# A change to a kernel

A Trainium2 kernel in Tile for eight cores. Each change is traced through the code before it is run; then its result is given, and at the end why.

## The inputs

From the reference program:

~~~python
kernel_name = 'mk_prb_d1_jaxref_r8_0d6f52'
_drawn_inputs = setup_float32
def setup_float32(seed: int=0):
    np.random.seed(seed)
    _w = jnp.asarray
    def _L0_attn_setup():
        import jax, jax.numpy as jnp
        import numpy as np
        DIM_IN, DIM_K, DIM_V, N_QUERY = (128, 128, 128, 8)
        def _kaiming_uniform(key, shape):
            fan_in = shape[-2] if len(shape) > 1 else shape[-1]
            gain = 1.0 / np.sqrt(3.0)
            bound = gain * np.sqrt(3.0 / fan_in)
            return jax.random.uniform(key, shape, jnp.float32, -bound, bound)
        key = jax.random.key(0)
        kx, kq, kk, kv, ko = jax.random.split(key, 5)
        x = jax.random.normal(kx, (4, 256, DIM_IN), dtype=jnp.float32)
        proj_q = _kaiming_uniform(kq, (N_QUERY, DIM_IN, DIM_K))
        proj_k = _kaiming_uniform(kk, (DIM_IN, DIM_K))
        proj_v = _kaiming_uniform(kv, (DIM_IN, DIM_V))
        proj_o = _kaiming_uniform(ko, (N_QUERY, DIM_IN, DIM_V))
        return {'x': x, 'proj_q': proj_q, 'proj_k': proj_k, 'proj_v': proj_v, 'proj_o': proj_o}
    _L0_attn_in = _L0_attn_setup()
    def _L0_ffn_setup():
        import jax, jax.numpy as jnp
        import numpy as np
        A, M, H = (4, 128, 128)
        E, N = (8, 512)
        key = jax.random.key(0)
        kx, k1, k2 = jax.random.split(key, 3)
        x = jax.random.normal(kx, (A, M, H), dtype=jnp.float32)
        w1 = jax.random.normal(k1, (E, H, N), dtype=jnp.float32) * 0.02
        w2 = jax.random.normal(k2, (E, N, H), dtype=jnp.float32) * 0.02
        return {'x': x, 'w1': w1, 'w2': w2}
    _L0_ffn_in = _L0_ffn_setup()
    _d = {'L0_attn_x': _L0_attn_in['x'], 'L0_attn_proj_q': _L0_attn_in['proj_q'], 'L0_attn_proj_k': _L0_attn_in['proj_k'], 'L0_attn_proj_v': _L0_attn_in['proj_v'], 'L0_attn_proj_o': _L0_attn_in['proj_o'], 'L0_ffn_w1': _L0_ffn_in['w1'], 'L0_ffn_w2': _L0_ffn_in['w2']}
    _x0 = _d['L0_attn_x']
    _d['L0_attn_x'] = jax.random.normal(jax.random.fold_in(jax.random.key(0), 1), (8, 1024, 128), dtype=_x0.dtype)
    del _x0
    return _d
def setup_float32(seed=0):
    import zlib
    import numpy as np
    out = dict(_drawn_inputs(seed))
    spreads = {}
    factors = {}
    for name, (base, spread) in spreads.items():
        noise = np.random.default_rng([zlib.crc32(name.encode()), seed]).standard_normal(out[name].shape)
        drawn = base * np.exp(spread * noise) if base else spread * noise
        out[name] = jnp.asarray(drawn.astype(out[name].dtype))
    for name, factor in factors.items():
        out[name] = (out[name] * factor).astype(out[name].dtype)
    return out
def setup_inputs():
    return {k: jnp.asarray(v).astype(jnp.bfloat16) for k, v in setup_float32(0).items()}
~~~

## The kernel

This version passes the check below.

~~~python
from contextlib import ExitStack
import concourse.bass as bass
from concourse import mybir
from concourse.libnrt import PhysicalAddress, get_dma_mask_from_physical, logical_to_physical_core_id
from concourse.masks import make_identity
BF = mybir.dt.bfloat16
F32 = mybir.dt.float32
ACT = mybir.ActivationFunctionType
ALU = mybir.AluOpType
ET = mybir.EngineType
CORES = ("core_a", "core_b", "hbm")
NH = 8
NB = 8
CB = 2
NC = NB // CB
CQ = CB * 128
GROUP = [list(range(8))]
def input_shard_spec():
    return {
        "L0_attn_x": (CORES, None, None),
        "L0_ffn_w1": (CORES, None, None),
        "L0_ffn_w2": (CORES, None, None),
    }
def kernel(tc, ins, outs):
    nc = tc.nc
    x = ins["L0_attn_x"][0].rearrange("(p j) d -> p j d", j=NB)
    wq, wk = ins["L0_attn_proj_q"], ins["L0_attn_proj_k"]
    wv, wo = ins["L0_attn_proj_v"], ins["L0_attn_proj_o"]
    w1, w2 = ins["L0_ffn_w1"][0], ins["L0_ffn_w2"][0]
    out = outs[0][:, :, :].rearrange("r (p j) d -> p r (j d)", j=NB)
    with ExitStack() as ctx:
        const = ctx.enter_context(tc.sbuf_pool(name="const", bufs=1))
        ptp = ctx.enter_context(tc.sbuf_pool(name="ptp", bufs=4))
        small = ctx.enter_context(tc.sbuf_pool(name="small", bufs=4))
        ring = ctx.enter_context(tc.psum_pool(name="ring", bufs=3))
        accp = ctx.enter_context(tc.psum_pool(name="accp", bufs=2))
        def ctile(shape, dt, name):
            return const.tile(shape, dt, name=name)
        xt = ctile([128, NB, 128], BF, "xt")
        wk_t = ctile([128, 128], BF, "wk_t")
        wv_t = ctile([128, 128], BF, "wv_t")
        wo_t = ctile([128, 4, 2, 128], BF, "wo_t")
        wq_t = ctile([128, NH, 128], BF, "wq_t")
        w1_t = ctile([128, 512], BF, "w1_t")
        w2_t = ctile([128, 4, 128], BF, "w2_t")
        wor = wo[:, :, :].rearrange("(a two) d v -> a (two d) v", two=2).rearrange("a (p e) v -> p a e v", e=2)
        wqr = wq[:, :, :].rearrange("h d k -> d h k")
        nc.sync.dma_start(out=xt[:, 0:4], in_=x[:, 0:4])
        nc.scalar.dma_start(out=xt[:, 4:8], in_=x[:, 4:8])
        nc.sync.dma_start(out=wo_t[:], in_=wor)
        nc.scalar.dma_start(out=wv_t[:], in_=wv[:, :])
        nc.scalar.preload_act_table_set("natural_log_exp_and_others")
        nc.sync.dma_start(out=wk_t[:], in_=wk[:, :])
        nc.sync.dma_start(out=wq_t[:, 0:2], in_=wqr[:, 0:2])
        nc.sync.dma_start(out=wq_t[:, 2:8], in_=wqr[:, 2:8])
        nc.sync.dma_start(out=w1_t[:], in_=w1[:, :])
        nc.sync.dma_start(out=w2_t[:], in_=w2[:, :].rearrange("(c n) h -> n c h", n=128))
        warm = ctile([128, 512], BF, "warm")
        nc.vector.memset(warm[:], 0.0)
        eps_t = ctile([128, 1], F32, "eps_t")
        nc.vector.memset(eps_t[:], 1e-5)
        ident = ctile([128, 128], BF, "ident")
        make_identity(nc, ident[:])
        qv = ctile([128, NB, NH, 258], BF, "qv")
        nc.gpsimd.memset(qv[:, :, :, 256:257], 1.0)
        mean_w = ctile([128, 1], BF, "mean_w")
        nc.vector.memset(mean_w[:], 1.0 / 512)
        xn = ctile([128, NB, 128], BF, "xn")
        xnT = ctile([128, NB, 128], BF, "xnT")
        xnTf = xnT[:].rearrange("p j t -> p (j t)")
        kT = ctile([128, NB, 128], BF, "kT")
        xbar = ctile([128, 1], BF, "xbar")
        nkbar = ctile([128, 1], F32, "nkbar")
        yacc = ctile([128, NB, 128], F32, "yacc")
        yout = ctile([128, NB, 128], BF, "yout")
        every = ctile([128, NC, 8, CQ], BF, "every")
        woT = ctile([128, 1152], BF, "woT")
        bw = ctile([128, NH, 128], BF, "bw")
        ge = ctile([128, 128], BF, "ge")
        gall = ctile([128, 8, 128], BF, "gall")
        g_t = ctile([128, 128], BF, "g_t")
        def slot(dt=F32):
            return ring.tile([128, 1024], dt, name="slot", tag="slot")
        def flat(ap):
            return ap.rearrange("p a b -> p (a b)")
        cc = ctx.enter_context(tc.collective(replica_groups=GROUP, shared_outs=[gall[:], every[:]], sems=1 + NC))
        ctx.enter_context(tc.manual_schedule(engines={ET.PE, ET.Activation, ET.DVE, ET.SP}))
        st = ctile([128, NB, 6], F32, "st")
        mv = ctile([128, NB, 2], F32, "mv")
        lnv = ctile([128, NB], F32, "lnv")
        rstd = ctile([128, NB], F32, "rstd")
        def stats(js):
            for j in js:
                nc.vector.bn_stats(st[:, j], xt[:, j])
        def aggr(js):
            for j in js:
                nc.vector.bn_aggr(mv[:, j], st[:, j])
            sl = slice(js[0], js[-1] + 1)
            nc.scalar.activation(lnv[:, sl], mv[:, sl, 1], ACT.Ln, bias=eps_t[:])
            nc.scalar.activation(rstd[:, sl], lnv[:, sl], ACT.Exp, scale=-0.5)
        def apply(js):
            for j in js:
                nc.vector.tensor_scalar(xn[:, j], xt[:, j], mv[:, j, 0:1], rstd[:, j:j + 1],
                                        ALU.subtract, ALU.mult)
        def transposes(u):
            xps[u] = slot(BF)
            for i in range(4):
                nc.tensor.transpose(xps[u][:, i * 128:(i + 1) * 128], xn[:, 4 * u + i], ident[:])
        def evac_transposes(u):
            nc.vector.tensor_copy(xnTf[:, u * 512:(u + 1) * 512], xps[u][:, 0:512])
        xps = {}
        def wo_transposes(u):
            ps = slot(BF)
            if u == 0:
                nc.tensor.transpose(ps[:, 0:128], wv_t[:], ident[:])
            for i in range(4):
                nc.tensor.transpose(ps[:, 128 + i * 128:256 + i * 128], wo_t[:, 2 * u + i // 2, i % 2], ident[:])
            if u == 0:
                nc.scalar.copy(woT[:, 0:640], ps[:, 0:640])
            else:
                nc.scalar.copy(woT[:, 640:1152], ps[:, 128:640])
        def bw_half(u):
            ps = slot()
            rhs = woT[:, 128 + u * 512:640 + u * 512].rearrange("v (a e p) -> v a p e", a=2, e=2)
            nc.tensor.matmul(ps[:, 0:512], woT[:, 0:128], rhs, start=True, stop=True)
            nc.scalar.copy(flat(bw[:, 4 * u:4 * u + 4]), ps[:, 0:512])
        ps = slot()
        for i in range(7):
            nc.tensor.matmul(ps[:, 0:512], warm[:, 0:128], warm[:], start=True, stop=True)
        stats(range(0, 4))
        aggr(range(0, 4))
        stats(range(4, 8))
        wo_transposes(0)
        apply(range(0, 4))
        bw_half(0)
        transposes(0)
        aggr(range(4, 8))
        evac_transposes(0)
        kps = accp.tile([128, 512], F32, name="acc", tag="acc")
        for j in range(4):
            nc.tensor.matmul(kps[:, 0:1], xn[:, j], mean_w[:], start=(j == 0), stop=(j == 3))
        nc.vector.tensor_copy(xbar[:], kps[:, 0:1])
        nc.tensor.matmul(kps[:, 1:2], wk_t[:], xbar[:], start=True, stop=True)
        nc.vector.tensor_scalar(nkbar[:], kps[:, 1:2], -1.0, None, ALU.mult)
        items = []
        def k_item(u):
            def fill(ps):
                if u == 1:
                    transposes(1)
                    evac_transposes(1)
                nc.tensor.matmul(ps[:, 0:512], wk_t[:], xnTf[:, u * 512:(u + 1) * 512], start=True, stop=True)
            def evac(ps):
                nc.scalar.activation(flat(kT[:, 4 * u:4 * u + 4]), ps[:, 0:512], ACT.Identity, bias=nkbar[:])
                if u == 0:
                    apply(range(4, 8))
            items.append((fill, evac, None))
        def p_item(h, u, eng):
            def fill(ps):
                nc.tensor.matmul(ps[:, 0:512], wq_t[:, h], xnTf[:, u * 512:(u + 1) * 512], start=True, stop=True)
                for i in range(4):
                    nc.tensor.matmul(ps[:, 512 + i * 128:640 + i * 128], xnT[:, 4 * u + i], bw[:, h],
                                     start=True, stop=True)
            def evac(ps):
                dst = qv[:, 4 * u:4 * u + 4, h, 0:256].rearrange("p j (t d) -> p t j d", t=2)
                src = ps[:].rearrange("p (t j d) -> p t j d", t=2, j=4)
                if eng == "a":
                    nc.scalar.copy(dst, src)
                else:
                    nc.vector.tensor_copy(dst, src)
            items.append((fill, evac, None))
        accs = {}
        def s_item(h, c, s):
            state = {}
            def fill(ps):
                for i in range(4):
                    nc.tensor.matmul(ps[:, i * CQ:(i + 1) * CQ], kT[:, s * 4 + i], qv[:, c * CB:(c + 1) * CB, h, 0:128],
                                     start=True, stop=True)
            def evac(ps):
                state["pt"] = pt = ptp.tile([128, 4, CQ], BF, name="pt", tag="pt")
                nc.scalar.activation(flat(pt[:]), ps[:], ACT.Exp)
            def post():
                pt = state["pt"]
                if s == 0:
                    accs[h, c] = accp.tile([128, 512], F32, name="acc", tag="acc")
                acc = accs[h, c]
                for i in range(4):
                    kb = s * 4 + i
                    for qb in range(CB):
                        nc.tensor.matmul(acc[:, qb * 129:(qb + 1) * 129], pt[:, i, qb * 128:(qb + 1) * 128],
                                         qv[:, kb, h, 128:257], start=(kb == 0 and qb == 0),
                                         stop=(kb == NB - 1 and qb == CB - 1), skip_group_check=True)
                if s == 1:
                    finish(h, c)
            items.append((fill, evac, post))
        def ffn_item():
            def fill(ps):
                for j in range(NB):
                    nc.tensor.matmul(ps[:, j * 128:(j + 1) * 128], xnT[:, j], g_t[:], start=True, stop=True)
            def evac(ps):
                nc.vector.tensor_tensor(flat(yacc[:, 0:CB]), ps[:, 0:CQ], flat(yacc[:, 0:CB]), ALU.add)
                nc.vector.tensor_tensor(flat(yacc[:, CB:NB]), ps[:, CQ:1024], flat(xt[:, CB:NB]), ALU.add)
            items.append((fill, evac, None))
        def finish(h, c):
            acc = accs.pop((h, c))
            rl = small.tile([128, CB], F32, name="rl", tag="rl")
            a = acc[:, 0:CB * 129].rearrange("p (j d) -> p j d", j=CB)
            nc.vector.reciprocal(rl[:], a[:, :, 128])
            for i in range(CB):
                b = c * CB + i
                prev = xt[:, b] if c == 0 and h == 0 else yacc[:, b]
                nc.vector.scalar_tensor_tensor(yout[:, b] if h == NH - 1 else yacc[:, b],
                                               a[:, i, 0:128], rl[:, i:i + 1], prev, ALU.mult, ALU.add)
            if h == NH - 1:
                gather(c)
        def ffn_weights():
            w1T = ctile([128, 4, 128], BF, "w1T")
            ps = slot(BF)
            for c in range(4):
                nc.tensor.transpose(ps[:, c * 128:(c + 1) * 128], w1_t[:, c * 128:(c + 1) * 128], ident[:])
            nc.vector.tensor_copy(flat(w1T[:]), ps[:, 0:512])
            def second():
                ps = slot()
                for c in range(4):
                    nc.tensor.matmul(ps[:, 0:128], w1T[:, c], w2_t[:, c], start=(c == 0), stop=(c == 3))
                nc.vector.tensor_copy(ge[:], ps[:, 0:128])
                inc = cc.remote_dma_broadcast_einops(gall[:], ge[:], remote_sem=cc.sems[0], repeat="R p f -> S p R f")
                cc.wait_inc(cc.sems[0], inc, acquire=[gall[:]])
                gs = ctile([128, 4, 128], F32, "gs")
                nc.gpsimd.tensor_tensor(gs[:], gall[:, 0:4], gall[:, 4:8], ALU.add)
                nc.gpsimd.tensor_tensor(gs[:, 0:2], gs[:, 0:2], gs[:, 2:4], ALU.add)
                nc.gpsimd.tensor_tensor(g_t[:], gs[:, 0], gs[:, 1], ALU.add)
            return second
        def gather(c):
            mine = flat(yout[:, c * CB:(c + 1) * CB])
            cols = slice(c * CQ, (c + 1) * CQ)
            nc.sync.dma_start(out=out[:, 0, cols], in_=mine)
            for arm in tc.SwitchCoreId([ET.Pool, ET.SP], n=256):
                rank = arm.logical % 8
                phys = [logical_to_physical_core_id(arm.logical - rank + r, arm.node_id_4) for r in range(8)]
                root = [p for p in range(128) if physical(p, arm.node_id_4) == arm.logical - rank][0]
                masks = {}
                for r in range(1, 8):
                    p = [p for p in range(128) if physical(p, arm.node_id_4) == arm.logical - rank + r][0]
                    masks[r] = get_dma_mask_from_physical(p, root)
                if rank == 0:
                    total = sum(bin(m).count("1") for m in masks.values())
                    cc.wait_inc(cc.sems[1 + c], total, acquire=[every[:, c]])
                    nc.sync.dma_start(out=out[:, 1:8, cols], in_=every[:, c, 1:8])
                else:
                    pa = PhysicalAddress.from_phys(root, node_id=arm.node_id_4)
                    cc.remote_dma(every[:, c, rank], mine, remote_sem=cc.sems[1 + c],
                                  pid=pa.pnc, routing_id=pa.rid, dma_engine_mask=masks[rank])
        def physical(p, node):
            from concourse.libnrt import physical_to_logical_core_id
            return physical_to_logical_core_id(p, node)
        k_item(0)
        p_item(0, 0, "a")
        p_item(1, 0, "v")
        p_item(2, 0, "a")
        k_item(1)
        s_item(0, 0, 0)
        p_item(0, 1, "v")
        s_item(0, 0, 1)
        p_item(1, 1, "v")
        for h in range(1, NH):
            s_item(h, 0, 0)
            if h + 2 < NH:
                p_item(h + 2, 0, "v")
            s_item(h, 0, 1)
            if h + 1 < NH:
                p_item(h + 1, 1, "a" if h % 2 else "v")
            if h == NH - 2:
                ffn_item()
        for c in range(1, NC):
            for h in range(NH):
                s_item(h, c, 0)
                s_item(h, c, 1)
        D = 2
        n = len(items)
        for i in range(n + D):
            if i < n:
                fill, evac, _ = items[i]
                ps = slot()
                fill(ps)
                evac(ps)
            if i >= D and items[i - D][2]:
                items[i - D][2]()
            if i == 2:
                wo_transposes(1)
            if i == 3:
                bw_half(1)
            if i == 10:
                second = ffn_weights()
            if i == 12:
                second()
~~~

## The check

Each version is built for the chip and then run in the instruction-level simulator with its race detector on. The run must end, and the outputs must be finite and agree with the reference within bounds. A version can fail by a data race, a semaphore race, a deadlock, NaN or inf, wrong values, a read of memory that it has not written, or a refusal by the build. The simulator fills memory that was never written with NaN and refuses most reads of bytes that still belong to an earlier tile. Tile gives a tile its slot at its first write; tiles of one tag take their slots in the order in which the code first writes them, while other ready work may be reordered; a deadlock over slots is found when the kernel is built.

## Change 1, to the kernel above

~~~diff
--- before.py
+++ after.py
@@ -14,6 +14,9 @@
 CB = 2
 NC = NB // CB
 CQ = CB * 128
+SHIFT = 50.0
+LIMIT = 110.0 ** 2
+AX = mybir.AxisListType.X
 GROUP = [list(range(8))]
 def input_shard_spec():
     return {
@@ -51,8 +54,8 @@
         nc.scalar.dma_start(out=wv_t[:], in_=wv[:, :])
         nc.scalar.preload_act_table_set("natural_log_exp_and_others")
         nc.sync.dma_start(out=wk_t[:], in_=wk[:, :])
-        nc.sync.dma_start(out=wq_t[:, 0:2], in_=wqr[:, 0:2])
-        nc.sync.dma_start(out=wq_t[:, 2:8], in_=wqr[:, 2:8])
+        nc.sync.dma_start(out=wq_t[:, 0:4], in_=wqr[:, 0:4])
+        nc.sync.dma_start(out=wq_t[:, 4:8], in_=wqr[:, 4:8])
         nc.sync.dma_start(out=w1_t[:], in_=w1[:, :])
         nc.sync.dma_start(out=w2_t[:], in_=w2[:, :].rearrange("(c n) h -> n c h", n=128))
         warm = ctile([128, 512], BF, "warm")
@@ -61,14 +64,21 @@
         nc.vector.memset(eps_t[:], 1e-5)
         ident = ctile([128, 128], BF, "ident")
         make_identity(nc, ident[:])
-        qv = ctile([128, NB, NH, 258], BF, "qv")
-        nc.gpsimd.memset(qv[:, :, :, 256:257], 1.0)
+        va = ctile([128, NB, NH, 130], BF, "va")
+        nc.gpsimd.memset(va[:, :, :, 128:129], 1.0)
+        ones = ctile([128, 1], BF, "ones")
+        nc.vector.memset(ones[:], 1.0)
         mean_w = ctile([128, 1], BF, "mean_w")
         nc.vector.memset(mean_w[:], 1.0 / 512)
         xn = ctile([128, NB, 128], BF, "xn")
         xnT = ctile([128, NB, 128], BF, "xnT")
         xnTf = xnT[:].rearrange("p j t -> p (j t)")
         kT = ctile([128, NB, 128], BF, "kT")
+        qT = ctile([128, NH, 1024], BF, "qT")
+        sq = ctile([128, NH, 1024], BF, "sq")
+        sqk = ctile([128, 1024], BF, "sqk")
+        alpha = ctile([128, 1], F32, "alpha")
+        good = ctile([128, 1], mybir.dt.int32, "good")
         xbar = ctile([128, 1], BF, "xbar")
         nkbar = ctile([128, 1], F32, "nkbar")
         yacc = ctile([128, NB, 128], F32, "yacc")
@@ -143,41 +153,72 @@
         nc.tensor.matmul(kps[:, 1:2], wk_t[:], xbar[:], start=True, stop=True)
         nc.vector.tensor_scalar(nkbar[:], kps[:, 1:2], -1.0, None, ALU.mult)
         items = []
-        def k_item(u):
+        def evac_to(eng, dst, src):
+            if eng == "a":
+                nc.scalar.copy(dst, src)
+            else:
+                nc.vector.tensor_copy(dst, src)
+        def keys(u):
+            ps = accp.tile([128, 512], F32, name="acc", tag="acc")
+            nc.tensor.matmul(ps[:], wk_t[:], xnTf[:, u * 512:(u + 1) * 512], start=True, stop=True)
+            nc.scalar.activation(flat(kT[:, 4 * u:4 * u + 4]), ps[:], ACT.Identity, bias=nkbar[:])
+        def q_first(u, eng):
+            ps = slot()
+            for i in range(4):
+                nc.tensor.matmul(ps[:, i * CQ:(i + 1) * CQ], wq_t[:, 4 * u + i], xnTf[:, 0:CQ], start=True, stop=True)
+            evac_to(eng, qT[:, 4 * u:4 * u + 4, 0:CQ], ps[:].rearrange("p (h q) -> p h q", h=4))
+        def q_item(h, eng):
             def fill(ps):
-                if u == 1:
-                    transposes(1)
-                    evac_transposes(1)
-                nc.tensor.matmul(ps[:, 0:512], wk_t[:], xnTf[:, u * 512:(u + 1) * 512], start=True, stop=True)
+                nc.tensor.matmul(ps[:, 0:512], wq_t[:, h], xnTf[:, CQ:CQ + 512], start=True, stop=True)
+                nc.tensor.matmul(ps[:, 512:768], wq_t[:, h], xnTf[:, CQ + 512:1024], start=True, stop=True)
             def evac(ps):
-                nc.scalar.activation(flat(kT[:, 4 * u:4 * u + 4]), ps[:, 0:512], ACT.Identity, bias=nkbar[:])
-                if u == 0:
-                    apply(range(4, 8))
+                evac_to(eng, qT[:, h, CQ:1024], ps[:, 0:768])
+                nc.gpsimd.tensor_tensor(sq[:, h, CQ:1024], qT[:, h, CQ:1024], qT[:, h, CQ:1024], ALU.mult)
             items.append((fill, evac, None))
-        def p_item(h, u, eng):
+        def v_item(j, eng):
             def fill(ps):
-                nc.tensor.matmul(ps[:, 0:512], wq_t[:, h], xnTf[:, u * 512:(u + 1) * 512], start=True, stop=True)
-                for i in range(4):
-                    nc.tensor.matmul(ps[:, 512 + i * 128:640 + i * 128], xnT[:, 4 * u + i], bw[:, h],
+                for u in range(2):
+                    nc.tensor.matmul(ps[:, u * 512:(u + 1) * 512], xnT[:, j], flat(bw[:, 4 * u:4 * u + 4]),
                                      start=True, stop=True)
             def evac(ps):
-                dst = qv[:, 4 * u:4 * u + 4, h, 0:256].rearrange("p j (t d) -> p t j d", t=2)
-                src = ps[:].rearrange("p (t j d) -> p t j d", t=2, j=4)
-                if eng == "a":
-                    nc.scalar.copy(dst, src)
-                else:
-                    nc.vector.tensor_copy(dst, src)
+                evac_to(eng, va[:, j, :, 0:128], ps[:].rearrange("p (h d) -> p h d", h=NH))
             items.append((fill, evac, None))
+        def run(item):
+            ps = slot()
+            item[0](ps)
+            item[1](ps)
+        nm = ctile([128, 2], BF, "nm")
+        nmax = ctile([128, 2, 2], F32, "nmax")
+        def bound(step, blocks, ps):
+            n = len(blocks)
+            for i, b in enumerate(blocks):
+                nc.tensor.matmul(ps[:, i:i + 1], b, ones[:], start=True, stop=True)
+            nk = 8 if step == 0 else 0
+            nc.vector.reduce_max(nm[:, 0:1], ps[:, nk:n], axis=AX)
+            if nk:
+                nc.vector.reduce_max(nm[:, 1:2], ps[:, 0:nk], axis=AX)
+            for k in range(2 if nk else 1):
+                nc.tensor.matmul(ps[:, 128 + k * 128:256 + k * 128], nm[:, k:k + 1].to_broadcast([128, 128]), ident[:],
+                                 start=True, stop=True)
+            m = 2 if nk else 1
+            nc.vector.reduce_max(nmax[:, step, 0:m], ps[:, 128:128 + m * 128].rearrange("p (k t) -> p k t", k=m),
+                                 axis=AX)
+            nc.vector.tensor_scalar(alpha[:] if nk else good[:], nmax[:, step, 0:1], nmax[:, 0, 1:2], LIMIT,
+                                    ALU.mult, ALU.is_le)
+            if not nk:
+                nc.vector.tensor_scalar(good[:], good[:], alpha[:], None, ALU.mult)
+        def square(dst, src):
+            nc.vector.tensor_tensor(dst, src, src, ALU.mult)
         accs = {}
         def s_item(h, c, s):
             state = {}
             def fill(ps):
                 for i in range(4):
-                    nc.tensor.matmul(ps[:, i * CQ:(i + 1) * CQ], kT[:, s * 4 + i], qv[:, c * CB:(c + 1) * CB, h, 0:128],
+                    nc.tensor.matmul(ps[:, i * CQ:(i + 1) * CQ], kT[:, s * 4 + i], qT[:, h, c * CQ:(c + 1) * CQ],
                                      start=True, stop=True)
             def evac(ps):
                 state["pt"] = pt = ptp.tile([128, 4, CQ], BF, name="pt", tag="pt")
-                nc.scalar.activation(flat(pt[:]), ps[:], ACT.Exp)
+                nc.scalar.activation(flat(pt[:]), ps[:], ACT.Exp, bias=-SHIFT, scale=alpha[:] if c == 0 else 1.0)
             def post():
                 pt = state["pt"]
                 if s == 0:
@@ -187,19 +228,51 @@
                     kb = s * 4 + i
                     for qb in range(CB):
                         nc.tensor.matmul(acc[:, qb * 129:(qb + 1) * 129], pt[:, i, qb * 128:(qb + 1) * 128],
-                                         qv[:, kb, h, 128:257], start=(kb == 0 and qb == 0),
+                                         va[:, kb, h, 0:129], start=(kb == 0 and qb == 0),
                                          stop=(kb == NB - 1 and qb == CB - 1), skip_group_check=True)
                 if s == 1:
                     finish(h, c)
             items.append((fill, evac, post))
+        def ffn_fill(ps):
+            for j in range(NB):
+                nc.tensor.matmul(ps[:, j * 128:(j + 1) * 128], xnT[:, j], g_t[:], start=True, stop=True)
         def ffn_item():
-            def fill(ps):
-                for j in range(NB):
-                    nc.tensor.matmul(ps[:, j * 128:(j + 1) * 128], xnT[:, j], g_t[:], start=True, stop=True)
             def evac(ps):
                 nc.vector.tensor_tensor(flat(yacc[:, 0:CB]), ps[:, 0:CQ], flat(yacc[:, 0:CB]), ALU.add)
                 nc.vector.tensor_tensor(flat(yacc[:, CB:NB]), ps[:, CQ:1024], flat(xt[:, CB:NB]), ALU.add)
-            items.append((fill, evac, None))
+            items.append((ffn_fill, evac, None))
+        def bound_item():
+            def fill(ps):
+                bound(1, [sq[:, h, q * 128:(q + 1) * 128] for h in range(NH) for q in range(CB, NB)], ps)
+            items.append((fill, lambda ps: None, None))
+        def slow_path():
+            ps = slot()
+            ffn_fill(ps)
+            nc.vector.tensor_tensor(flat(yacc[:]), ps[:], flat(xt[:]), ALU.add)
+            m = ctile([128, 1], F32, "slow_m")
+            r = ctile([128, 1], F32, "slow_r")
+            pb = ctile([128, NB, 128], BF, "slow_p")
+            pT = ctile([128, NB, 128], BF, "slow_pT")
+            for h in range(NH):
+                for b in range(NB):
+                    ps = slot()
+                    for u in range(2):
+                        nc.tensor.matmul(ps[:, u * 512:(u + 1) * 512], qT[:, h, b * 128:(b + 1) * 128],
+                                         flat(kT[:, 4 * u:4 * u + 4]), start=True, stop=True)
+                    nc.vector.reduce_max(m[:], ps[:], axis=AX, negate=True)
+                    nc.scalar.activation(flat(pb[:]), ps[:], ACT.Exp, bias=m[:])
+                    pp = slot(BF)
+                    for kb in range(NB):
+                        nc.tensor.transpose(pp[:, kb * 128:(kb + 1) * 128], pb[:, kb], ident[:])
+                    nc.vector.tensor_copy(flat(pT[:]), pp[:])
+                    acc = accp.tile([128, 512], F32, name="acc", tag="acc")
+                    for kb in range(NB):
+                        nc.tensor.matmul(acc[:, 0:129], pT[:, kb], va[:, kb, h, 0:129],
+                                         start=(kb == 0), stop=(kb == NB - 1))
+                    nc.vector.reciprocal(r[:], acc[:, 128:129])
+                    nc.vector.scalar_tensor_tensor(yacc[:, b], acc[:, 0:128], r[:], yacc[:, b], ALU.mult, ALU.add)
+            nc.vector.memset(kT[:], 0.0)
+            nc.vector.memset(va[:, :, :, 0:128], 0.0)
         def finish(h, c):
             acc = accs.pop((h, c))
             rl = small.tile([128, CB], F32, name="rl", tag="rl")
@@ -253,24 +326,47 @@
         def physical(p, node):
             from concourse.libnrt import physical_to_logical_core_id
             return physical_to_logical_core_id(p, node)
-        k_item(0)
-        p_item(0, 0, "a")
-        p_item(1, 0, "v")
-        p_item(2, 0, "a")
-        k_item(1)
+        keys(0)
+        apply(range(4, 8))
+        q_first(0, "a")
+        wo_transposes(1)
+        bw_half(1)
+        v_item(0, "a")
+        run(items.pop())
+        q_first(1, "a")
+        transposes(1)
+        evac_transposes(1)
+        square(sq[:, 0:4, 0:CQ], qT[:, 0:4, 0:CQ])
+        keys(1)
+        v_item(1, "v")
+        run(items.pop())
+        square(sq[:, 4:8, 0:CQ], qT[:, 4:8, 0:CQ])
+        square(sqk[:], flat(kT[:]))
+        v_item(2, "a")
+        run(items.pop())
+        bound(0, [sqk[:, i * 128:(i + 1) * 128] for i in range(8)]
+              + [sq[:, h, q * 128:(q + 1) * 128] for h in range(NH) for q in range(CB)],
+              accp.tile([128, 512], F32, name="acc", tag="acc"))
         s_item(0, 0, 0)
-        p_item(0, 1, "v")
+        v_item(3, "v")
         s_item(0, 0, 1)
-        p_item(1, 1, "v")
-        for h in range(1, NH):
+        v_item(4, "v")
+        v_item(5, "v")
+        s_item(1, 0, 0)
+        v_item(6, "a")
+        v_item(7, "v")
+        s_item(1, 0, 1)
+        for h in range(2, NH):
             s_item(h, 0, 0)
-            if h + 2 < NH:
-                p_item(h + 2, 0, "v")
+            q_item(h - 2, "v")
             s_item(h, 0, 1)
-            if h + 1 < NH:
-                p_item(h + 1, 1, "a" if h % 2 else "v")
+            if h < 4:
+                q_item(h + 4, "v")
+            if h == 6:
+                bound_item()
             if h == NH - 2:
                 ffn_item()
+        check_at = len(items) - 1
         for c in range(1, NC):
             for h in range(NH):
                 s_item(h, c, 0)
@@ -285,10 +381,10 @@
                 evac(ps)
             if i >= D and items[i - D][2]:
                 items[i - D][2]()
-            if i == 2:
-                wo_transposes(1)
-            if i == 3:
-                bw_half(1)
+            if i == check_at:
+                ok = nc.values_load(good[0:1, 0:1], engines=[ET.PE, ET.Activation, ET.DVE], min_val=0, max_val=1)
+                with tc.If(ok == 0, preferred_fallthrough_block=False):
+                    slow_path()
             if i == 10:
                 second = ffn_weights()
             if i == 12:
~~~

### Trace

1. The diff in order.
 - Constants `SHIFT`, `LIMIT` and `AX` are added, and the `wq_t` load is split at 4 instead of 2.
 - `qv` goes; `va`, `ones`, `qT`, `sq`, `sqk`, `alpha` and `good` come.
 - `k_item` and `p_item` become `keys`, `q_first`, `q_item`, `v_item` and `run`. `bound` and `square` are new.
 - `s_item` reads `qT` and `va`, and its Exp gets `bias=-SHIFT` and a scale.
 - `ffn_fill`, `bound_item` and `slow_path` are added.
 - The prologue and the item order are rewritten, and `check_at` is recorded.
 - In the main loop the `i == 2` and `i == 3` calls go, and a `values_load` with a `tc.If` comes.
 - Pool tags stay `slot` and `acc`. The collective and its semaphores are untouched.

2. Weights. `q_first(0)` reads heads 0 to 3, which `wq_t[:, 0:4]` delivers; `q_first(1)` reads 4 to 7 from the second DMA. Both write the tile that is read, so Tile orders them. Closed.

3. Space. `qv` took 8·8·258·2 = 33024 bytes per partition. The new large tiles are `va` 16640, `qT` 16384, `sq` 16384, and `sqk`, `slow_p` and `slow_pT` at 2048 each, 55552 in all: growth near 22 KiB. The rest (`every` 16384, `pt` 4·2048, and items of 1 to 4 KiB) leaves the total far below the 208 KiB that the Trainium skill's SBUF page gives as usable. PSUM stays 3·2 + 2·1 = 8 banks.

4. Prologue. Is `bw` complete before `v_item(0)`? `bw_half(0)` ran earlier, and `wo_transposes(1)` and `bw_half(1)` stand before `v_item(0)`, so `bw[:, 0:8]` is written. `q_first` reads `xnTf[:, 0:256]`, which `evac_transposes(0)` wrote. `v_item(0)` to `v_item(2)` run at once through `run(items.pop())` and use `xnT` blocks 0 to 2. `keys(1)` follows `evac_transposes(1)`, which follows `apply(range(4, 8))`. All are written first.

5. First bound. It is given 8 `sqk` blocks and 8·2 `sq` blocks, 24 columns of an `acc` bank. `nk` is 8, so `nm[:, 0:1]` takes columns 8 to 23 (queries) and `nm[:, 1:2]` takes 0 to 7 (keys). The broadcast products land in columns 128 to 383, inside 512. `alpha` becomes the product test against 12100, so 1.0 or 0.0. Query and key squared norms near 128/3 leave the product below the limit for these inputs. Each reduce has one PSUM input, as required. Closed.

6. Who writes `va[:, j, :, 0:128]` before each `post`? Outside `slow_path`, only `v_item(j)` does; the `nc.gpsimd.memset` covers column 128 alone. Items after the prologue number as follows: 0 `s_item(0,0,0)`, 1 `v_item(3)`, 2 `s_item(0,0,1)`, 3 `v_item(4)`, 4 `v_item(5)`, 5 `s_item(1,0,0)`, 6 `v_item(6)`, 7 `v_item(7)`, 8 `s_item(1,0,1)`.
 The loop calls `items[i - D][2]()` with `D = 2`, after the fill and evac of item i.
 - i = 2: post of item 0 reads `va` blocks 0 to 3. Blocks 0, 1 and 2 come from the prologue and block 3 from item 1. Good.
 - i = 4: post of item 2 has s = 1, so `kb = s * 4 + i` runs 4, 5, 6, 7. Blocks 4 and 5 were written at i = 3 and i = 4. Blocks 6 and 7 are written by items 6 and 7, at i = 6 and i = 7.
 So at i = 4 the matmul's moving operand `va[:, kb, h, 0:129]` with kb = 6, h = 0 names 128 columns that no instruction written so far has filled.

7. Could the scheduler place `v_item(6)` first? Dependencies follow the order in which the code writes the accesses: the read at i = 4 precedes the write at i = 6, so the edge is write-after-read and holds the write back. PE is also among the engines under `manual_schedule`. The read meets never-written bytes, NaN in the simulator.

8. Is the same true of head 1? Item 5's post at i = 7 reads blocks 0 to 3, and item 8's post at i = 10 reads 4 to 7, all written by i = 7. Only the head 0 post is early.

9. Second bound. `q_item(h - 2)` for h = 2 to 7 covers heads 0 to 5, and `q_item(h + 4)` for h = 2 and 3 covers 6 and 7. `bound_item()` is appended in the h = 6 pass, while `q_item(5)` is appended in the h = 7 pass. The blocks `sq[:, 5, 256:1024]` are therefore read with no write before them: the prologue squares reach only `0:CQ`. This is a second read of the same kind, later in time. `good` rests on a maximum that takes in these blocks.

10. Slots around the check. At `check_at`, item `s_item(7,0,1)`, one `acc` tile is open for (7, 0), and `slow_path` cycles the other slot with each tile finished before the next. The ring tile of that item is already evacuated. No cycle shows. The slow path would mix an earlier partial sum into head 7, but it matters only when the branch is taken.

11. Exp with `bias=-SHIFT`. The Trainium skill's ScalarE page allows immediate scale and bias or per-partition pointers. Scores with a spread near 4 give exponents of roughly −70 to −30, within bf16 range. Whether the builder accepts a nonzero float there is not decided by the printed lines.

12. Weighing. The read of `va` blocks 6 and 7 at i = 4 is fixed by the item order and `D`, is met on every schedule, and precedes the `sq` read. The forecast is that the run fails by reading memory never written.

Verdict before the run: it reads memory that it has not written, or goes out of bounds (chance of passing: 3 in 100).

### Result

The version deadlocked.

~~~text
concourse.bass_interp.DeadlockException: Deadlock detected!
Tile acc_763 (needed by I-733, BassTileConditionalBlock from kernel.py::386) is waiting for a slot of tag 'acc' (without tag= or offset=, a tile's tag is its name) of pool 'accp' (bufs=2); only 1 of that tag's slots is held (by acc_712), but this control-flow block can't start until as many are free as its body uses.
If the tiles on a line above must be live at the same time, raise bufs= for their tag or give some of them another tag.
Core 0, ins I-2415, InstMatmult from kernel.py::217 deadlocked waiting for instruction I-2412, InstMemset from kernel.py::274 to complete in instruction I-2415
Core 0, ins I-2415, InstMatmult from kernel.py::217 deadlocked waiting for instruction I-733, BassTileConditionalBlock from kernel.py::386 to start in instruction I-2415
Core 0, ins I-2415, InstMatmult from kernel.py::217 deadlocked waiting for instruction I-2392, InstMatmult from kernel.py::266 to start in instruction I-2415
Core 0, ins I-2416, InstMatmult from kernel.py::217 deadlocked waiting for instruction I-2412, InstMemset from kernel.py::274 to complete in instruction I-2416
Core 0, ins I-2416, InstMatmult from kernel.py::217 deadlocked waiting for instruction I-2415, InstMatmult from kernel.py::217 to start in instruction I-2416
Core 0, ins I-2416, InstMatmult from kernel.py::217 deadlocked waiting for instruction I-2392, InstMatmult from kernel.py::266 to start in instruction I-2416
Core 0, ins I-2417, InstMatmult from kernel.py::217 deadlocked waiting for instruction I-2416, InstMatmult from kernel.py::217 to start in instruction I-2417
Core 0, ins I-2417, InstMatmult from kernel.py::217 deadlocked waiting for instruction I-2415, InstMatmult fro
~~~

## Trying a fix

The block at 386 (I-733) needs every `acc` slot its body uses, but `acc_712` holds one. `q_item(5)` stands between the two head 7 score items, so `s_item(7, 0, 0)` is at `check_at - 2`: its post opens `accs[7, 0]` just before the `tc.If`. The next post closes that tile, but its matmuls (I-2415, line 217) wait for the block and its memset (I-2412). The rest of the message is cut. The repair must put the check before any head 7 post, yet after all q items and before unscaled scores. Queueing head 5 earlier does both; a later check would let unguarded scores through. The same move writes `sq` head 5 before `bound_item`, step 9. Step 6's early post of item 2 needs `v_item(6)` and `v_item(7)` sooner.

~~~diff
--- before.py
+++ after.py
@@ -350,17 +350,18 @@
         s_item(0, 0, 0)
         v_item(3, "v")
-        s_item(0, 0, 1)
         v_item(4, "v")
         v_item(5, "v")
-        s_item(1, 0, 0)
+        s_item(0, 0, 1)
         v_item(6, "a")
         v_item(7, "v")
+        s_item(1, 0, 0)
         s_item(1, 0, 1)
         for h in range(2, NH):
             s_item(h, 0, 0)
-            q_item(h - 2, "v")
+            if h < 7:
+                q_item(h - 2, "v")
             s_item(h, 0, 1)
-            if h < 4:
-                q_item(h + 4, "v")
+            if h < 5:
+                q_item(h + 3, "v")
             if h == 6:
                 bound_item()
~~~

At `check_at` the item two back is now `ffn_item`, without a post, and head 6 has finished, so no `acc` tile is open. The q items cover 0 to 4 and 5 to 7, all before `bound_item`. The post of `s_item(0, 0, 1)`, now item 4, runs at i = 6, after items 5 and 6 fill `va` blocks 6 and 7. No tile is added. The remaining risk is a fault in the conditional or numerics that the deadlock hid. Chance of passing: 82 in 100.

The patched version passed the check.

The pass confirms the three moves together; none ran alone, the slow path's values are not shown unless its branch ran, and the patched version was not run on a chip. The patch cures the fault for the check and gives up no part of the change. Checking before the post call would also free the slot. "its matmuls (I-2415, line 217)" is false: line 217 is the score matmul in `s_item`'s `fill`, which reads `kT`; line 274 clears `kT`. The matmuls of the closing post read `va`, which line 275 clears, so by the code they wait for the block too.

## Why change 1 failed

The deciding rule is that an If is scheduled as one discrete unit, which is Tile's rule; that it needs all the slots of its body free before it starts comes from the message. `slow_path()` writes 64 `acc` tiles in turn, so it uses both slots of `accp`. The tile of (7, 0) holds one of them, and its last uses, in the second post and in `finish(7, 0)`, come after the block in the code. Before the change no such block stood in the loop: each `acc` tile waited only for the release of an earlier one, whose last use came earlier in the code.

On a chip. The build stops while the instructions are being ordered, so no program exists and nothing reaches a chip.

The trace in hindsight. Step 10 stood at the place: "one `acc` tile is open for (7, 0), and `slow_path` cycles the other slot". It assumed that the body could start with one slot while the other was held. `bufs=2`, the repeated `accp.tile` in `slow_path` and the position of `finish(7, 0)` beyond the check showed otherwise.

The counts of steps 6 to 9 hold, but neither early read was run. The patched version has neither: `v_item(7)` is item 6 and the post of `s_item(0, 0, 1)` comes at i = 6, after that item's evacuation, and all eight `q_item` calls stand before `bound_item`. Step 12 ranked by run time a failure that could only come after the build, where a slot deadlock is found first.

To carry over. When a conditional block that allocates pool tiles is put among other work, as in a software-pipelined loop, count for each tag the slots held by tiles first written before the block and last used after it. Where the body itself uses none of those tiles and their last uses cannot be scheduled ahead of the block, the rest must be at least as many as the slots that the body uses, because the block starts as one unit.
